# A change to a kernel

A Trainium2 kernel in raw Bass. Each change is traced through the code before it is run; then its result is given, and at the end why.

## The inputs

From the reference program:

~~~python
kernel_name = 'mk_early_fusion_d1_tok_img256_r4_ef3f9c'
~~~

The reference program's inputs, by name, type and shape:

~~~text
x: float32 [64, 64, 64, 1]
txt: float32 [64, 32, 64]
L0_tok_p_w: float32 [32, 3]
L0_tok_p_b: float32 [32]
L0_tok_fw: float32 [4, 2, 32, 32, 12, 12, 2]
L0_tok_w1_w: float32 [4, 32, 32]
L0_tok_w1_b: float32 [4, 32]
L0_tok_w2_w: float32 [4, 32, 32]
L0_tok_w2_b: float32 [4, 32]
L0_tok_q1_w: float32 [4, 32]
L0_tok_q1_b: float32 [4]
L0_tok_q2_w: float32 [1, 4]
L0_tok_q2_b: float32 [1]
L0_ffn_Wg: float32 [64, 8]
L0_ffn_bg: float32 [8]
L0_ffn_bias: float32 [8]
L0_ffn_W1: float32 [8, 64, 128]
L0_ffn_b1: float32 [8, 128]
L0_ffn_W2: float32 [8, 128, 64]
L0_ffn_b2: float32 [8, 64]
~~~

## The kernel

This version passes the check below. Parts that the changes do not touch are left out, as marked.

~~~python
from contextlib import ExitStack
import numpy as np
import concourse.bass as bass
from concourse import mybir
ALU = mybir.AluOpType
ACT = mybir.ActivationFunctionType
AX = mybir.AxisListType
F32 = mybir.dt.float32
F16 = mybir.dt.float16
P = 128
B = 64
S = 64
C = 32
L = 4
MODES = 12
KX = 2 * MODES
MID = 4
OCT = 8
NOCT = C // OCT
N = OCT * B
XP = 16
CH = MODES * B
HC = CH // 2
TXT = 32
SEQ = S + TXT
D = 64
NT = 48
E = 8
HID = 128
# ... lines 30 to 72 left out
def paced(eng, first, lo, hi, last, step):
    for k in range(first, lo):
        step(k, k % 2, k // 2)
    with eng.Fori(lo // 2, hi // 2) as i:
        for p in range(2):
            step(i * 2 + p, p, i)
    for k in range(hi, last):
        step(k, k % 2, k // 2)
def paced4(eng, lo, hi, last, step):
    for k in range(lo):
        step(k, k % 4, k // 2)
    with eng.Fori(0, (hi - lo) // 4) as i:
        for n in range(lo, lo + 4):
            step(i * 4 + n, n % 4, i * 2 + n // 2)
    for k in range(hi, last):
        step(k, k % 4, k // 2)
def wait_alone(eng, sem, value, passed):
    eng.wait_ge(sem, value)
    if not isinstance(value, int):
        eng.sem_inc(passed, 1)
def inside(k, lo, hi):
    return not isinstance(k, int) or lo <= k < hi
def operator_stage(nc, A, scratch, tokens_out):
    with ExitStack() as ctx:
        def sb(name, shape, dt=F32):
            return ctx.enter_context(nc.sbuf_tensor(name, shape, dt))
        def sem(name):
            return ctx.enter_context(nc.semaphore(name))
        TT = 5
# ... lines 102 to 104 left out
        half = sb("half", [P, XP, N])
        qacc = sb("qacc", [P, XP, N])
        zt = sb("zt", [P, MODES // 2, N])
# ... lines 108 to 143 left out
        ps = ctx.enter_context(nc.psum_tensor("ps", [P, 8, 512], F32))
# ... lines 145 to 149 left out
        def ea(g):
            return tab[:, T_EA + P * g:T_EA + P * (g + 1)]
        def by_octet(ap):
            return ap.rearrange("p (c o b) -> p o c b", c=16, o=OCT)
        def octets_of(ap):
            return ap.rearrange("p (o c b) -> p o c b", c=16, o=OCT)
# ... lines 156 to 178 left out
        NCONST = 9 + 4 * 3
        z_d, u_d, t_d, r_d = (scratch[n] for n in ("z", "u", "t", "r"))
        def prime(eng, *sems):
            for s in sems:
                eng.sem_inc(s, 1)
        block = ctx.enter_context(nc.Block())
        def layers(eng, octets, spectral, epilogue):
            spectral(0, True)
            with eng.Fori(0, L - 1) as l:
                octets(l, True)
                spectral(l + 1, False)
            octets(L - 1, False)
            epilogue()
        def in_layer(eng, main):
            main(0, True, False)
            with eng.Fori(1, NOCT - 1) as n:
                main(n, True, True)
            main(NOCT - 1, False, True)
        def register(*values):
            return not all(isinstance(v, int) for v in values)
        def new_modes_store(eng, m, j, g, new_modes, passed):
            wait_alone(eng, x_ev[j % 2], m * 3 + j // 2 + 1, passed)
            dst = new_modes[:, :, 64 * (2 * j + g):64 * (2 * j + g) + 64].rearrange("o k b -> k o b")
            eng.dma_start(dst, rr[64 * g:64 * g + 48, j % 2, :].rearrange("p (o b) -> p o b", o=OCT)
                          ).then_inc(r_st[g][j % 2], 16)
        def z_store(eng, l, c, q, h, passed):
            wait_alone(eng, zo_ev, l * MODES + c + 1, passed)
            for ri in range(2):
                row = 64 * h + 32 * ri
                eng.dma_start(z_d[c + (KX * ri + MODES * h), :, :, :].rearrange("y o b -> o y b"),
                              zo[row:row + 32, q, :].rearrange("p (y b) -> p y b", b=B)).then_inc(z_st[h][q], 16)
        A_STEPS = MODES // 2
        T_PARTS = ((0, 8), (8, 12), (12, 16))
        X_STEPS = {14: (0,), 15: (1, 2), 16: (3, 4), 17: (5,)}
# ... lines 213 to 215 left out
            def const(dst, src):
                sp.dma_start(dst, src).then_inc(const_ld, 16)
# ... lines 218 to 233 left out
            def t_store(m, n, part):
                k0, k1 = T_PARTS[part]
                wait_alone(sp, y_ev, m * XP + k1, sp_passed)
                for g in range(2):
                    for x2 in range(2):
                        row, x0 = 64 * g + 24 * x2, 4 * k0 + 2 * g + x2
                        dst = t_d[bass.ds(n * S + x0, k1 - k0, 4), :, :, :].rearrange("k r y n -> (r y) k n")
                        sp.dma_start(dst, half[row:row + 24, k0:k1, :]).then_inc(t_st[part], 16)
            def tt_load(m, n, j):
                if j == 0:
                    for stored in t_st:
                        wait_alone(sp, stored, m * 64 + 64, sp_passed)
                if j == TT or (j == 0 and (register(m) or m > 0)):
                    wait_alone(sp, x_mm, m * 6 + (1 if j == TT else 0), sp_passed)
                for ri in range(2):
                    sp.dma_start(tt[64 * ri:64 * ri + 64, j % TT, :, :],
                                 t_d[bass.ds(n * S, S), ri, 2 * j:2 * j + 2, :]).then_inc(tt_ld[j % TT], 16)
# ... lines 251 to 261 left out
                def w_load(c, q):
                    sp.dma_start(wch[:, q, :], A["fwt"][l, :, c, :]).then_inc(w_ld[q], 16)
                def rs_load(c, q):
                    for h in range(2):
                        for ri in range(2):
                            row, n = 64 * h + 32 * ri, (OCT if first else C)
                            src = r_d[0:n, KX * ri + MODES * h + c, :]
                            sp.dma_start(rs[row:row + n, q, :], src).then_inc(rs_ld[q], 16)
                def load(c, q, i):
                    if isinstance(c, int) and c < 4:
                        rs_load(c, q)
                    elif inside(c, 4, MODES):
                        wait_alone(sp, w2_mm, l * MODES + c - 3, sp_passed)
                        rs_load(c, q)
                        wait_alone(sp, mix_mm, l * MODES + c - 3, sp_passed)
                        w_load(c, q)
                    if inside(c, 4, MODES + 4):
                        z_store(sp, l, c - 4, q, 1, sp_passed)
# ... lines 280 to 285 left out
                def u_store(n, bt, src=None):
                    m = l * NOCT + n
                    wait_alone(sp, a_lo, m * MODES + 2 * bt + 2 + 1, sp_passed)
                    sp.dma_start(u_d[bass.ds(n * P, P), :, 2 * bt:2 * bt + 2, :],
                                 u[:, bt % 2, :, :, :] if src is None else src).then_inc(u_st[bt % 2], 16)
# ... lines 291 to 320 left out
                        def r_store(j):
                            new_modes_store(sp, m, j, 1, r_d[bass.ds((n - 1) * OCT, OCT)], sp_passed)
# ... lines 323 to 348 left out
            def epilogue():
                sp.wait_ge(h_ev, XP)
                for b in range(4):
                    sp.dma_start(tokens_out[:, :, b, :].rearrange("c k (a y) -> a (c k) y", y=32),
                                 half[b:b + 29:4, :, :].rearrange("p k n -> p (k n)").rearrange(
                                     "p (m y) -> p m y", y=32)).then_inc(h_st, 16)
                sp.wait_ge(h_st, 16 * 4)
            layers(sp, octets, spectral, epilogue)
        @block.gpsimd
        def _(pool):
            g_ = nc.gpsimd
            g_.memset(w1all[:, :, :], 0.0)
            g_.memset(w2all[:, :, :], 0.0)
            g_.memset(wg[:, 0, :], 0.0).then_inc(zeroed, 1)
            g_.memset(b2all[:, :, :], 0.0)
            g_.memset(peak[:, :], 0.0)
            g_.memset(ones[:, :], 1.0)
            g_.memset(zt[:, :, :], 0.0)
            g_.memset(spec[:, 0:6, :], 0.0)
            g_.memset(spec[:, 6:12, :], 0.0).then_inc(zeroed, 1)
            for j in range(6):
                new_modes_store(pool, 0, j, 0, r_d[0:OCT], pool_passed)
            def spectral(l, first):
                def step(c, q, i):
                    z_store(pool, l, c, q, 0, pool_passed)
                paced4(pool, 4, 12, MODES, step)
            def octets(l, forward):
                def zt_load(n, stored=()):
                    wait_alone(pool, a_mm, (l * NOCT + n) * MODES + 1, pool_passed)
                    pool.dma_start(zt[48:49, 0, :], A["b1w"][bass.ds(l, 1), bass.ds(n * N, N)]).then_inc(zt_ld, 16)
                    for s in stored:
                        wait_alone(pool, s, l * 96 + 96, pool_passed)
                    src = z_d[:, :, bass.ds(n * OCT, OCT), :].rearrange("k (i g) o b -> g k i (o b)", g=2)
                    for g in range(2):
                        pool.dma_start(zt[64 * g:64 * g + 48, :, :], src[g]).then_inc(zt_ld, 16)
                zt_load(0, z_st[0] + z_st[1])
                with pool.Fori(1, NOCT) as n:
                    zt_load(n)
                if forward:
                    with pool.Fori(0, NOCT) as n:
                        for j in range(6):
                            new_modes_store(pool, l * NOCT + 1 + n, j, 0, r_d[bass.ds(n * OCT, OCT)], pool_passed)
            layers(pool, octets, spectral, lambda: None)
        def forward_x_evac(on, m, j):
            eng = nc.scalar if on == 0 else nc.vector
            if j % 2 == on:
                eng.wait_ge(x_mm, m * 6 + j + 1)
                if register(m) or m > 0 or j >= 2:
                    for g in range(2):
                        eng.wait_ge(r_st[g][on], m * 48 + 16 * (j // 2))
                copy = nc.scalar.copy if on == 0 else nc.vector.tensor_copy
                copy(rr[:, on, :], ps_a[on]).then_inc(x_ev[on], 1)
# ... lines 401 to 403 left out
            def high_half(m, ky, q, to=None, banks=ps_a):
                act.wait_ge(a_mm, m * MODES + ky + 1 + 1)
                if to is None:
                    act.wait_ge(u_st[q // 2], m * 48 + ((ky - q) * 4 + 1))
                    to = u[:, q // 2, :, :, :]
                nc.scalar.activation(to[:, 0, q % 2, :], banks[ky % len(banks)], ACT.Copy, scale=scale).then_inc(a_hi, 1)
# ... lines 410 to 464 left out
            def octets(l, forward):
                act.wait_ge(scale_ok, l + 1)
                for ky in range(MODES):
                    high_half(l * NOCT, ky, ky % 4, u_first[ky // 2], ps_first)
                in_layer(act, lambda n, more, after:
                         main(l * NOCT + n + 1, l * NOCT + n, forward, more, after and forward))
                if forward:
                    for j in range(6):
                        forward_x_evac(0, l * NOCT + NOCT, j)
            def epilogue():
                act.wait_ge(qb_ok, 1)
                act.wait_ge(q_ad, (1 + L * NOCT) * XP)
                def step(k, p, i):
                    nc.scalar.activation(qacc[:, k, :], qacc[:, k, :], ACT.Relu, bias=qb[:, 0:1]).then_inc(q_act, 1)
                paced(act, 0, 0, XP, XP, step)
            layers(act, octets, spectral, epilogue)
        @block.vector
        def _(dve):
# ... lines 483 to 523 left out
            def low_half(m, ky, q, to=None, banks=ps_a):
                dve.wait_ge(a_hi, m * MODES + ky + 1 + 1)
                to = u[:, q // 2, :, :, :] if to is None else to
                v.scalar_tensor_tensor(out=to[:, 1, q % 2, :], in0=banks[ky % len(banks)], scalar=scale,
                                       in1=to[:, 0, q % 2, :], op0=ALU.mult, op1=ALU.subtract).then_inc(a_lo, 1)
# ... lines 529 to 560 left out
            def scale_of_layer(l):
                done = [0]
                def then(ins):
                    done[0] += 1
                    ins.then_inc(peak_ok, 1)
                    dve.wait_ge(peak_ok, l * 7 + done[0])
                then(v.tensor_reduce(peak[0:C, MODES:], b1t[:, bass.ds(l, 1)], AX.X, ALU.max, apply_absolute_value=True))
                then(v.tensor_reduce(scl[:, 0:1], peak[:, :], AX.X, ALU.max))
                dve.wait_ge(row_mm, l + 1)
                v.tensor_reduce(scl[0:1, 1:2], ps_a[0][0:1, 0:P], AX.X, ALU.max).then_inc(one_ok, 1)
                dve.wait_ge(all_mm, l + 1)
                then(v.tensor_scalar(scl[:, 2:3], ps_a[1][:, 0:1], 16.0, 2.0 ** -60, ALU.mult, ALU.max))
# ... lines 573 to 578 left out
            def spectral(l, first):
# ... lines 580 to 583 left out
                def step(c, q, i):
                    p = q % 2
                    if inside(c, 0, MODES):
# ... lines 587 to 590 left out
                        v.tensor_tensor(fst[:, p, :].rearrange("p (a n) -> p a n", a=2), ps_w2,
                                        spec[:, c, :].rearrange("p (a n) -> p a n", a=2), ALU.add).then_inc(f_new, 1)
                        dve.wait_ge(f_new, (l * MODES + c) * 2 + 1)
                        v.tensor_scalar(fst[:, p, 0:B], fst[:, p, 0:B],
                                        b2all[:, bass.ds(l, 1), bass.ds(c, 1)].rearrange("p l c -> p (l c)"),
                                        None, ALU.add).then_inc(f_new, 1)
                    if inside(c, 2, MODES + 2):
                        dve.wait_ge(w1_mm, l * MODES + c - 1)
# ... lines 599 to 609 left out
            def octets(l, forward):
                for ky in range(MODES):
                    low_half(l * NOCT, ky, ky % 4, u_first[ky // 2], ps_first)
                in_layer(dve, lambda n, more, after:
                         main(l * NOCT + n + 1, l * NOCT + n, forward, more, after and forward))
                if forward:
                    for j in range(6):
                        forward_x_evac(1, l * NOCT + NOCT, j)
            def epilogue():
                def step(k, p, i):
                    dve.wait_ge(q2_mm, k + 1)
                    dst = half[0:32, :, :].rearrange("p k n -> p (k n)").rearrange("p (c k y) -> p k c y", c=16, k=XP)
                    v.tensor_scalar(dst[:, bass.ds(k, 1), :, :].rearrange("p k c y -> p (k c) y"),
                                    ps_a[p][0:32, :].rearrange("p (c y) -> p c y", c=16),
                                    q2b[:, 0:1], None, ALU.add).then_inc(h_ev, 1)
                paced(dve, 0, 0, XP, XP, step)
            layers(dve, octets, spectral, epilogue)
        @block.tensor
        def _(pe):
# ... lines 629 to 641 left out
            def stage_a(m, ky, banks=ps_a):
                pe.wait_ge(a_lo, m * MODES + max(ky + 1 - len(banks), 0) + 1)
                mm(banks[ky % len(banks)], ea(ky % 2), zt[:, ky // 2, :], start=True, stop=True).then_inc(a_mm, 1)
            def forward_x(m, j, adone):
                if j < 2 and (register(adone) or adone > 0):
                    pe.wait_ge(a_lo, adone * MODES + j)
                pe.wait_ge(tt_ld[j % TT], m * (64 if j % TT == 0 else 32) + 32 * (j // TT) + 32)
                if register(m) or m > 0 or j >= 2:
                    pe.wait_ge(x_ev[j % 2], m * 3 + j // 2)
                for g in range(2):
                    last = mm(ps_a[j % 2][64 * g:64 * g + 64, :], d2, tt[:, j % TT, g, :], start=True, stop=True)
                last.then_inc(x_mm, 1)
# ... lines 654 to 694 left out
            def start_a(m, gdone):
                pe.wait_ge(zt_ld, m * (16 * 3) + 16 * 3)
                for par in range(2):
                    pe.wait_ge(x_ev[par], gdone * 3)
# ... lines 699 to 755 left out
            def epilogue():
                def step(k, p, i):
                    if not isinstance(k, int) or k >= 2:
                        pe.wait_ge(h_ev, k - 1)
                    pe.wait_ge(q_act, k + 1)
                    mm(ps_a[p][0:32, :], q2m[:, :], qacc[:, k, :], start=True, stop=True).then_inc(q2_mm, 1)
                paced(pe, 0, 2, XP, XP, step)
            layers(pe, octets, spectral, epilogue)
def token_stage(nc, A, h_d, out):
    with ExitStack() as ctx:
        def sb(name, shape, dt=F32):
            return ctx.enter_context(nc.sbuf_tensor(name, shape, dt))
        def sem(name):
            return ctx.enter_context(nc.semaphore(name))
        NG = NT // 4
        NC = NT // 8
        SCALE = 256.0
        WSCALE = 1024.0
        tok = sb("tok", [P, NT, D])
        f = sb("f", [P, NT, D])
        att = sb("att", [P, NT, D])
        tmp = sb("tmp", [P, NT, D])
        z = att
        fhl = sb("fhl", [P, 3, NT, 2, D], F16)
        x = sb("x", [P, 3, NT * P], F16)
        zt = fhl[:, 0, :, :, :].rearrange("p t c d -> p (t c d)").bitcast(F32)
# ... lines 782 to 785 left out
        st = sb("st", [P, 8, NT])
# ... lines 787 to 793 left out
        b1 = sb("b1", [P, E])
        b2 = sb("b2", [P, 2, P])
        bgb = sb("bgb", [P, 2, E])
        lg = sb("lg", [P, NT, E])
        cw = sb("cw", [P, NT, E])
        pick = sb("pick", [P, 2, NT, E])
        wt32 = sb("wt32", [P, NT * P])
# ... lines 801 to 803 left out
        ps = ctx.enter_context(nc.psum_tensor("ps_tok", [P, 8, 512], F32))
        ld, small, chain, rooted = sem("ld"), sem("small"), sem("chain"), sem("rooted")
        sp_passed = sem("sp_passed_tok")
        to_root, root_ok = sem("to_root"), sem("root_ok")
        idh_ok, split_ok = sem("idh_ok"), sem("split_ok")
        p_mm, p_ev = sem("p_mm"), [sem("p_ev0"), sem("p_ev1")]
        s_mm, exp_ok, fj_ok, pv_mm = (sem(n) for n in ("s_mm", "exp_ok", "fj_ok", "pv_mm"))
        ot_ok, ot_mm, att_ok = (sem(n) for n in ("ot_ok", "ot_mm", "att_ok"))
        z_ok, zt_mm, zt_ok, lg_mm, cw_ok, wt_mm, wt_ok = (sem(n) for n in (
            "z_ok", "zt_mm", "zt_ok", "lg_mm", "cw_ok", "wt_mm", "wt_ok"))
        h_mm, h_ok, wb_mm, hw_ok, y_mm, y_ok, yt_mm, o_ok, o_st = (sem(n) for n in (
            "th_mm", "th_ok", "wb_mm", "hw_ok", "ty_mm", "ty_ok", "yt_mm", "o_ok", "o_st"))
        N_LD, N_SMALL = 10, 11
        def prime(eng, *sems):
            for s in sems:
                eng.sem_inc(s, 1)
        block = ctx.enter_context(nc.Block())
        @block.sync
        def _(sp):
            tv = A["txt"].rearrange("b s d -> b (s d)")
            tf = tok[:, :, :].rearrange("p t d -> p (t d)")
            for b in range(4):
                sp.dma_start(tf[2 * b:2 * b + 121:8, :], h_d[:, 0:12, b, :]).then_inc(ld, 16)
                sp.dma_start(tf[2 * b + 1:2 * b + 122:8, 0:16 * D], h_d[:, 12:16, b, :]).then_inc(ld, 16)
            sp.dma_start(tf[1:P:2, 16 * D:], tv).then_inc(ld, 16)
            sp.dma_start(idt[:, :], A["table"][:, T_ID:T_ID + P]).then_inc(ld, 16)
            sp.wait_ge(rooted, 1)
            for dst, src in (
                    (self32[:, :], A["table"][:, T_SEL:T_END]),
                    (w1[0:64, 0, :, :], A["ew1"].rearrange("e c h -> c e h")),
                    (w1[64:P, 1, :, :], A["ew1"].rearrange("e c h -> c e h")),
                    (w2[:, :, :], A["ew2"].rearrange("e h c -> h e c")),
                    (wgt[0:64, 0:E], A["wg"]), (wgt[64:P, E:], A["wg"]),
                    (b1[:, :], A["eb1"]), (b2[0:E, 0, 0:D], A["eb2"]), (b2[0:E, 1, D:], A["eb2"]),
                    (bgb[:, 0, :], A["bg"]), (bgb[:, 1, :], A["bias"])):
                sp.dma_start(dst, src).then_inc(small, 16)
            ov = out.rearrange("b (r t) d -> (b r) (t d)", r=2)
            with sp.Fori(0, NC) as q:
                wait_alone(sp, o_ok, q + 1 + 1, sp_passed)
                sp.dma_start(ov[:, bass.ds(q * 8 * D, 8 * D)], tok[:, bass.ds(q * 8, 8), :].rearrange("p t d -> p (t d)")
                             ).then_inc(o_st, 16)
            sp.wait_ge(o_st, 16 * NC)
        @block.gpsimd
        def _(pool):
            g = nc.gpsimd
            g.memset(w1[:, :, :, :], 0.0)
            g.memset(wgt[:, :], 0.0)
            g.memset(b2[:, :, :], 0.0)
            g.memset(wt32[:, :], 0.0)
            g.memset(wth[:, :], 0.0).then_inc(rooted, 1)
        def wide(col, n=D):
            return col[:, :, None].broadcast_to([P, NT, n])
        @block.vector
        def _(dve):
            prime(dve, ot_ok, att_ok, hw_ok, y_ok, o_ok, p_ev[1])
            v = nc.vector
            done = [0]
            def then(ins):
                done[0] += 1
                ins.then_inc(chain, 1)
                dve.wait_ge(chain, done[0])
            n_root = [0]
            def center(src, dst):
                then(v.tensor_reduce(st[:, 0, :], src[:, :, :], AX.X, ALU.add))
                then(v.tensor_scalar(st[:, 0, :], st[:, 0, :], 1.0 / D, None, ALU.mult))
                then(v.tensor_tensor(dst[:, :, :], src[:, :, :], wide(st[:, 0, :]), ALU.subtract))
                then(v.tensor_tensor(tmp[:, :, :], dst[:, :, :], dst[:, :, :], ALU.mult))
                then(v.tensor_reduce(st[:, 1, :], tmp[:, :, :], AX.X, ALU.add))
                v.tensor_scalar(st[:, 2, :], st[:, 1, :], 1.0 / D, 1e-5, ALU.mult, ALU.add).then_inc(to_root, 1)
                n_root[0] += 1
                dve.wait_ge(root_ok, n_root[0])
                then(v.reciprocal(st[:, 3, :], st[:, 2, :]))
            dve.wait_ge(ld, 16 * N_LD)
            v.tensor_copy(idh[:, :], idt[:, :]).then_inc(idh_ok, 1)
            center(tok, f)
            then(v.tensor_tensor(st[:, 4, :], st[:, 1, :], st[:, 3, :], ALU.mult))
            then(v.tensor_scalar(st[:, 4, :], st[:, 4, :], 1e-12, None, ALU.max))
            then(v.reciprocal(st[:, 5, :], st[:, 4, :]))
            then(v.tensor_tensor(st[:, 4, :], st[:, 5, :], st[:, 3, :], ALU.mult))
            then(v.tensor_tensor(f[:, :, :], f[:, :, :], wide(st[:, 4, :]), ALU.mult))
            then(v.tensor_scalar(fhl[:, 0, :, 0, :], f[:, :, :], SCALE, None, ALU.mult))
            then(v.scalar_tensor_tensor(out=fhl[:, 0, :, 1, :], in0=f[:, :, :], scalar=SCALE, in1=fhl[:, 0, :, 0, :],
                                        op0=ALU.mult, op1=ALU.subtract))
            for c in range(2):
                v.tensor_copy(fhl[:, 1, :, c, :], fhl[:, 0, :, 0, :])
                last = v.tensor_copy(fhl[:, 2, :, c, :], fhl[:, 0, :, 1, :])
            last.then_inc(split_ok, 1)
            with dve.Fori(0, NG // 2) as i:
                dve.wait_ge(p_mm, i * 2 + 2)
                v.tensor_copy(x[:, :, bass.ds(i * 1024 + 512, 512)], ps[:, 3:6, :]).then_inc(p_ev[1], 1)
            with dve.Fori(0, NC) as ci:
                def step(j, p, i):
                    if not (isinstance(j, int) and j < 2):
                        dve.wait_ge(pv_mm, ci * NT + j - 1)
                    else:
                        dve.wait_ge(att_ok, ci + 1)
                    v.tensor_copy(fj[:, p, :], f[:, bass.ds(j, 1), :].rearrange("p t d -> p (t d)")
                                  ).then_inc(fj_ok, 1)
                paced(dve, 0, 2, NT, NT, step)
                dve.wait_ge(pv_mm, ci * NT + NT)
                v.tensor_copy(ot[:, :], ps[:, 4, :]).then_inc(ot_ok, 1)
                dve.wait_ge(ot_mm, ci + 1)
                v.tensor_copy(att[:, bass.ds(ci * 8, 8), :].rearrange("p (h s) d -> p s h d", h=2),
                              ps[:, 5, :].rearrange("p (s h d) -> p s h d", s=4, h=2)).then_inc(att_ok, 1)
            dve.wait_ge(exp_ok, NC * NT + 1)
            dve.wait_ge(att_ok, NC + 1)
            then(v.tensor_reduce(st[:, 4, :], rs[:, :, :], AX.X, ALU.add))
            then(v.reciprocal(st[:, 5, :], st[:, 4, :]))
            then(v.tensor_scalar(st[:, 5, :], st[:, 5, :], 1.0 - 0.8, None, ALU.mult))
            then(v.tensor_tensor(att[:, :, :], att[:, :, :], wide(st[:, 5, :]), ALU.mult))
            then(v.scalar_tensor_tensor(out=att[:, :, :], in0=f[:, :, :], scalar=0.8, in1=att[:, :, :],
                                        op0=ALU.mult, op1=ALU.add))
            then(v.tensor_tensor(tmp[:, :, :], att[:, :, :], att[:, :, :], ALU.mult))
            v.tensor_reduce(st[:, 1, :], tmp[:, :, :], AX.X, ALU.add).then_inc(to_root, 1)
            n_root[0] += 1
            dve.wait_ge(root_ok, n_root[0])
            then(v.tensor_scalar(st[:, 4, :], st[:, 1, :], 1e-12, None, ALU.max))
            then(v.reciprocal(st[:, 5, :], st[:, 4, :]))
            then(v.tensor_tensor(att[:, :, :], att[:, :, :], wide(st[:, 5, :]), ALU.mult))
            then(v.tensor_tensor(tok[:, :, :], tok[:, :, :], att[:, :, :], ALU.add))
            center(tok, z)
            v.tensor_tensor(z[:, :, :], z[:, :, :], wide(st[:, 3, :]), ALU.mult).then_inc(z_ok, 1)
            for i in range(NC):
                dve.wait_ge(zt_mm, i + 1)
                v.tensor_copy(zt[:, 512 * i:512 * i + 512], ps[:, i % 2, :]).then_inc(zt_ok, 1)
            dve.wait_ge(small, 16 * N_SMALL)
            then(v.tensor_tensor(bgb[:, 0, :], bgb[:, 0, :], bgb[:, 1, :], ALU.add))
            dve.wait_ge(lg_mm, 1)
            then(v.tensor_tensor(lg[:, :, :], ps[:, 2, 0:NT * E].rearrange("p (t e) -> p t e", e=E),
                                 bgb[:, 0:1, :].broadcast_to([P, NT, E]), ALU.add))
            for n in range(2):
                top = st[:, 4 + n, :]
                then(v.tensor_reduce(top, lg[:, :, :], AX.X, ALU.max))
                then(v.tensor_tensor(pick[:, n, :, :], lg[:, :, :], wide(top, E), ALU.is_equal))
                then(v.memset(st[:, 6, :], 1.0))
                for i in range(E):
                    then(v.tensor_tensor(pick[:, n, :, i], pick[:, n, :, i], st[:, 6, :], ALU.mult))
                    then(v.tensor_tensor(st[:, 6, :], st[:, 6, :], pick[:, n, :, i], ALU.subtract))
                if n == 0:
                    then(v.scalar_tensor_tensor(out=lg[:, :, :], in0=pick[:, 0, :, :], scalar=-3e38,
                                                in1=lg[:, :, :], op0=ALU.mult, op1=ALU.add))
            v.tensor_tensor(st[:, 6, :], st[:, 5, :], st[:, 4, :], ALU.subtract).then_inc(to_root, 1)
            n_root[0] += 1
            dve.wait_ge(root_ok, n_root[0])
            then(v.tensor_scalar(st[:, 0, :], st[:, 6, :], 1.0, None, ALU.add))
            then(v.reciprocal(st[:, 1, :], st[:, 0, :]))
            then(v.tensor_tensor(st[:, 2, :], st[:, 1, :], st[:, 6, :], ALU.mult))
            then(v.tensor_tensor(cw[:, :, :], pick[:, 0, :, :], wide(st[:, 1, :], E), ALU.mult))
            then(v.tensor_tensor(lg[:, :, :], pick[:, 1, :, :], wide(st[:, 2, :], E), ALU.mult))
            v.tensor_tensor(cw[:, :, :], cw[:, :, :], lg[:, :, :], ALU.add).then_inc(cw_ok, 1)
            v.tensor_copy(sel[:, :], self32[:, :]).then_inc(cw_ok, 1)
            dve.wait_ge(rooted, 1)
            for i in range(NG):
                dve.wait_ge(wt_mm, i + 1)
                cols = slice(512 * i, 512 * i + 512)
                src = ps[0:E, 3 + i % 2, :]
                v.tensor_copy(wt32[0:E, cols], src)
                then(v.tensor_scalar(wth[0:E, cols], src, WSCALE, None, ALU.mult))
                v.scalar_tensor_tensor(out=wth[32:32 + E, cols], in0=src, scalar=WSCALE, in1=wth[0:E, cols],
                                       op0=ALU.mult, op1=ALU.subtract).then_inc(wt_ok, 1)
            with dve.Fori(0, NC) as q:
                for i in range(E):
                    for par in range(2):
                        dve.wait_ge(wb_mm, q * (2 * E) + (2 * i + par + 1))
                        dve.wait_ge(h_ok, q * (2 * E) + (2 * i + par + 1) + 1)
                        if i >= 2:
                            dve.wait_ge(y_mm, q * E + (i - 1))
                        v.tensor_tensor(hw[:, i % 2, par, :], ps[:, 4 + par, :], hb[:, i % 2, par, :], ALU.mult
                                        ).then_inc(hw_ok, 1)
                dve.wait_ge(y_mm, q * E + E)
                v.tensor_copy(ot[:, :], ps[:, 6, :]).then_inc(y_ok, 1)
                dve.wait_ge(yt_mm, q + 1)
                chunk = tok[:, bass.ds(q * 8, 8), :].rearrange("p t d -> p (t d)")
                v.tensor_tensor(chunk, ps[:, 7, :], chunk, ALU.add).then_inc(o_ok, 1)
        @block.scalar
        def _(act):
            prime(act, exp_ok, h_ok, p_ev[0])
            def root(n, cols):
                act.wait_ge(to_root, n)
                nc.scalar.activation(st[:, cols, :], st[:, cols, :], ACT.Sqrt).then_inc(root_ok, 1)
            root(1, slice(1, 3))
            with act.Fori(0, NG // 2) as i:
                act.wait_ge(p_mm, i * 2 + 1)
                nc.scalar.copy(x[:, :, bass.ds(i * 1024, 512)], ps[:, 0:3, :]).then_inc(p_ev[0], 1)
            with act.Fori(0, NC) as ci:
                def step(j, p, i):
                    act.wait_ge(s_mm, ci * NT + j + 1)
                    if not (isinstance(j, int) and j < 2):
                        act.wait_ge(pv_mm, ci * NT + j - 1)
                    else:
                        act.wait_ge(ot_ok, ci + 1)
                    nc.scalar.activation(e[:, p, :], ps[:, 2 * p:2 * p + 2, :].rearrange("p a n -> p (a n)"), ACT.Exp,
                                         scale=1.0 / (SCALE * SCALE),
                                         accum_out=rs[:, bass.ds(j, 1), bass.ds(ci, 1)].rearrange("p t c -> p (t c)")
                                         ).then_inc(exp_ok, 1)
                paced(act, 0, 2, NT, NT, step)
            root(2, slice(1, 2))
            root(3, slice(1, 3))
            act.wait_ge(to_root, 4)
            nc.scalar.activation(st[:, 6, :], st[:, 6, :], ACT.Exp).then_inc(root_ok, 1)
            act.wait_ge(small, 16 * N_SMALL)
            with act.Fori(0, NC) as q:
                for i in range(E):
                    for par in range(2):
                        act.wait_ge(h_mm, q * (2 * E) + (2 * i + par + 1))
                        if i >= 2:
                            act.wait_ge(hw_ok, q * (2 * E) + (2 * i + par - 3) + 1)
                        else:
                            act.wait_ge(hw_ok, q * (2 * E) + 1)
                        nc.scalar.activation(hb[:, i % 2, par, :], ps[:, 2 * (i % 2) + par, :], ACT.Relu,
                                             bias=b1[:, i:i + 1]).then_inc(h_ok, 1)
        @block.tensor
        def _(pe):
            mm = nc.tensor.matmul
            pe.wait_ge(idh_ok, 1)
            pe.wait_ge(split_ok, 1)
            with pe.Fori(0, NG // 2) as i:
                for p in range(2):
                    pe.wait_ge(p_ev[p], i + 1)
                    for kind in range(3):
                        for t in range(4):
                            src = fhl[:, kind, bass.ds(i * 8 + (4 * p + t), 1), :, :].rearrange("p t c d -> p (t c d)")
                            last = mm(ps[:, 3 * p + kind, P * t:P * t + P], src, idh[:, :], start=True, stop=True)
                    last.then_inc(p_mm, 1)
            for p in range(2):
                pe.wait_ge(p_ev[p], NG // 2 + 1)
            with pe.Fori(0, NC) as ci:
                def step(j, p, i):
                    if inside(j, 0, NT):
                        if not (isinstance(j, int) and j < 2):
                            pe.wait_ge(exp_ok, ci * NT + j - 1 + 1)
                        else:
                            pe.wait_ge(exp_ok, ci * NT + 1)
                        for h in range(2):
                            for kind in range(2):
# ... lines 1039 to 1041 left out
                    if inside(j, 1, NT + 1):
                        pe.wait_ge(exp_ok, ci * NT + j + 1)
                        pe.wait_ge(fj_ok, ci * NT + j)
                        if isinstance(j, int) and j == 1:
                            pe.wait_ge(ot_ok, ci + 1)
                        q = 1 - p
                        for h in range(2):
# ... lines 1049 to 1051 left out
                paced(pe, 0, 2, NT, NT + 1, step)
                pe.wait_ge(ot_ok, ci + 1 + 1)
                pe.wait_ge(att_ok, ci + 1)
                for s in range(4):
                    last = nc.tensor.transpose(ps[:, 5, P * s:P * s + P], ot[:, P * s:P * s + P], idt[:, :])
                last.then_inc(ot_mm, 1)
            pe.wait_ge(z_ok, 1)
            for i in range(NC):
                if i >= 2:
                    pe.wait_ge(zt_ok, i - 1)
                for s in range(4):
                    t = 8 * i + 2 * s
                    src = z[:, t:t + 2, :].rearrange("p t d -> p (t d)")
                    last = nc.tensor.transpose(ps[:, i % 2, P * s:P * s + P], src, idt[:, :])
                last.then_inc(zt_mm, 1)
            pe.wait_ge(small, 16 * N_SMALL)
            pe.wait_ge(zt_ok, NC)
            for i in range(NT // 2):
                last = mm(ps[:, 2, 2 * E * i:2 * E * i + 2 * E], zt[:, P * i:P * i + P], wgt[:, :], start=True, stop=True)
            last.then_inc(lg_mm, 1)
            pe.wait_ge(cw_ok, 2)
            for i in range(NG):
                if i >= 2:
                    pe.wait_ge(wt_ok, i - 1)
                for s in range(4):
                    t = 8 * (i // 2) + 2 * s + i % 2
                    last = nc.tensor.transpose(ps[0:E, 3 + i % 2, P * s:P * s + P], cw[:, t, :], idt[:, :])
                last.then_inc(wt_mm, 1)
            pe.wait_ge(wt_ok, NG)
            with pe.Fori(0, NC) as q:
                def down(i):
                    for par in range(2):
                        pe.wait_ge(hw_ok, q * (2 * E) + (2 * i + par + 1) + 1)
                        last = mm(ps[64 * par:64 * par + 64, 6, :], w2[:, i, :], hw[:, i % 2, par, :],
                                  start=False, stop=(i == E - 1))
                    last.then_inc(y_mm, 1)
                for i in range(E):
                    for par in range(2):
                        if i >= 2:
                            pe.wait_ge(h_ok, q * (2 * E) + (2 * i + par - 3) + 1)
                        else:
                            pe.wait_ge(h_ok, q * (2 * E) + 1)
                        mm(ps[:, 2 * (i % 2) + par, :], w1[:, par, i, :], zt[:, bass.ds(q * 512, 512)],
                           start=True, stop=True).then_inc(h_mm, 1)
                    for par in range(2):
                        if i >= 1:
                            pe.wait_ge(hw_ok, q * (2 * E) + (2 * i + par - 1) + 1)
                        else:
                            pe.wait_ge(hw_ok, q * (2 * E) + 1)
                        mm(ps[:, 4 + par, :], sel[:, P * i:P * i + P], wth[:, bass.ds(q * 1024 + 512 * par, 512)],
                           start=True, stop=True).then_inc(wb_mm, 1)
                    if i == 0:
                        pe.wait_ge(y_ok, q + 1)
                        for par in range(2):
                            mm(ps[:, 6, :], b2[:, par, :], wt32[:, bass.ds(q * 1024 + 512 * par, 512)],
# ... lines 1107 to 1109 left out
                down(E - 1)
                pe.wait_ge(y_ok, q + 1 + 1)
                pe.wait_ge(o_ok, q + 1)
                for s in range(4):
                    last = nc.tensor.transpose(ps[:, 7, P * s:P * s + P], ot[:, P * s:P * s + P], idt[:, :])
                last.then_inc(yt_mm, 1)
def build_kernel(nc, A, out):
    scratch = {
        "z": nc.dram_tensor("modes_scratch", [2 * KX, MODES, C, B], F32).ap(),
        "r": nc.dram_tensor("new_modes_scratch", [C, 2 * KX, CH], F32).ap(),
        "u": nc.dram_tensor("inverse_scratch", [NOCT * P, 2, MODES, N], F16).ap(),
        "t": nc.dram_tensor("forward_scratch", [NOCT * S, 2, MODES, N], F32).ap(),
    }
    h_d = nc.dram_tensor("h_scratch", [16, XP, 4, 4 * S], F32).ap()
    operator_stage(nc, A, scratch, h_d)
    token_stage(nc, A, h_d, out)
def kernel(**inputs):
    import concourse.bacc as _bacc
    from concourse.bass_utils import run_bass_kernel_spmd as _run
    def get(name):
        return np.asarray(inputs[name])
    def tok(name):
        return get("L0_tok_" + name)
    pw, pb, fw = tok("p_w"), tok("p_b"), tok("fw")
    by_mode = fw.transpose(0, 1, 2, 4, 5, 6, 3)
    arrays = {
# ... lines 1136 to 1145 left out
        "q1b": np.tile(np.repeat(tok("q1_b"), 4), 8)[:, None],
        "q2c": np.tile(np.repeat(tok("q2_w")[0], 4), 8)[:, None],
# ... lines 1148 to 1161 left out
    A = {name[3:]: nc.dram_tensor(name, a.shape, mybir.dt.from_np(a.dtype), kind="ExternalInput").ap()
         for name, a in arrays.items()}
    out = nc.dram_tensor("out_dram", (B, SEQ, D), F32, kind="ExternalOutput").ap()
# ... lines 1165 to 1168 left out
~~~

## The check

Each version is built for the chip and then run in the instruction-level simulator with its race detector on. The run must end, and the outputs must be finite and agree with the reference within bounds. A version can fail by a data race, a semaphore race, a deadlock, NaN or inf, wrong values, a read of memory that it has not written, or a refusal by the build. The simulator fills memory that was never written with NaN and refuses most reads of bytes that still belong to an earlier tile. The race detector takes semaphore waits and drains, with what follows from them, as order. Queue order serves between TensorE's matmuls and transposes, except in the row-tile case below; on another engine it does not order a compute instruction's write after an earlier compute instruction's read, whatever the distance. It also counts as data races, when nothing orders them, two engines on one PSUM bank and 32-partition quadrant, reads included; two matmuls from different row tiles of one tiling mode into one bank and quadrant; and two Pool instructions in which different Q7 cores both read or both write the same 16 partitions, the cores being counted from each operand's start partition. A wait on an engine's compute instruction covers its earlier compute instructions. Most reads of SBUF or PSUM bytes last written under another tensor's name are refused, padding included.

## Change 1, to the kernel above

~~~diff
--- before.py
+++ after.py
@@ -768,6 +768,7 @@
         def sem(name):
             return ctx.enter_context(nc.semaphore(name))
         NG = NT // 4
+        HALVES = slice(0, NT // 2), slice(NT // 2, NT)
         NC = NT // 8
         SCALE = 256.0
         WSCALE = 1024.0
@@ -794,6 +795,7 @@
         b1 = sb("b1", [P, E])
         b2 = sb("b2", [P, 2, P])
         bgb = sb("bgb", [P, 2, E])
+        order = sb("order", [P, E])
         lg = sb("lg", [P, NT, E])
         cw = sb("cw", [P, NT, E])
         pick = sb("pick", [P, 2, NT, E])
@@ -805,6 +807,7 @@
         ld, small, chain, rooted = sem("ld"), sem("small"), sem("chain"), sem("rooted")
         sp_passed = sem("sp_passed_tok")
         to_root, root_ok = sem("to_root"), sem("root_ok")
+        to_square, square_ok = sem("to_square"), sem("square_ok")
         idh_ok, split_ok = sem("idh_ok"), sem("split_ok")
         p_mm, p_ev = sem("p_mm"), [sem("p_ev0"), sem("p_ev1")]
         s_mm, exp_ok, fj_ok, pv_mm = (sem(n) for n in ("s_mm", "exp_ok", "fj_ok", "pv_mm"))
@@ -852,10 +855,10 @@
             g.memset(wt32[:, :], 0.0)
             g.memset(wth[:, :], 0.0).then_inc(rooted, 1)
         def wide(col, n=D):
-            return col[:, :, None].broadcast_to([P, NT, n])
+            return col[:, :, None].broadcast_to([P, col.shape[1], n])
         @block.vector
         def _(dve):
-            prime(dve, ot_ok, att_ok, hw_ok, y_ok, o_ok, p_ev[1])
+            prime(dve, ot_ok, att_ok, hw_ok, y_ok, o_ok)
             v = nc.vector
             done = [0]
             def then(ins):
@@ -863,32 +866,46 @@
                 ins.then_inc(chain, 1)
                 dve.wait_ge(chain, done[0])
             n_root = [0]
-            def center(src, dst):
-                then(v.tensor_reduce(st[:, 0, :], src[:, :, :], AX.X, ALU.add))
-                then(v.tensor_scalar(st[:, 0, :], st[:, 0, :], 1.0 / D, None, ALU.mult))
-                then(v.tensor_tensor(dst[:, :, :], src[:, :, :], wide(st[:, 0, :]), ALU.subtract))
-                then(v.tensor_tensor(tmp[:, :, :], dst[:, :, :], dst[:, :, :], ALU.mult))
-                then(v.tensor_reduce(st[:, 1, :], tmp[:, :, :], AX.X, ALU.add))
-                v.tensor_scalar(st[:, 2, :], st[:, 1, :], 1.0 / D, 1e-5, ALU.mult, ALU.add).then_inc(to_root, 1)
+            def root(ins):
                 n_root[0] += 1
-                dve.wait_ge(root_ok, n_root[0])
-                then(v.reciprocal(st[:, 3, :], st[:, 2, :]))
+                ins.then_inc(to_root, 1)
+            def center(src, dst, T):
+                then(v.tensor_reduce(st[:, 0, T], src[:, T, :], AX.X, ALU.add))
+                then(v.tensor_scalar(st[:, 0, T], st[:, 0, T], 1.0 / D, None, ALU.mult))
+                v.tensor_tensor(dst[:, T, :], src[:, T, :], wide(st[:, 0, T]), ALU.subtract).then_inc(to_square, 1)
+            n_square = [0]
+            def squares(T):
+                n_square[0] += 1
+                dve.wait_ge(square_ok, n_square[0])
+                return v.tensor_reduce(st[:, 1, T], tmp[:, T, :], AX.X, ALU.add)
+            def variance(T):
+                then(squares(T))
+                root(v.tensor_scalar(st[:, 2, T], st[:, 1, T], 1.0 / D, 1e-5, ALU.mult, ALU.add))
             dve.wait_ge(ld, 16 * N_LD)
             v.tensor_copy(idh[:, :], idt[:, :]).then_inc(idh_ok, 1)
-            center(tok, f)
-            then(v.tensor_tensor(st[:, 4, :], st[:, 1, :], st[:, 3, :], ALU.mult))
-            then(v.tensor_scalar(st[:, 4, :], st[:, 4, :], 1e-12, None, ALU.max))
-            then(v.reciprocal(st[:, 5, :], st[:, 4, :]))
-            then(v.tensor_tensor(st[:, 4, :], st[:, 5, :], st[:, 3, :], ALU.mult))
-            then(v.tensor_tensor(f[:, :, :], f[:, :, :], wide(st[:, 4, :]), ALU.mult))
-            then(v.tensor_scalar(fhl[:, 0, :, 0, :], f[:, :, :], SCALE, None, ALU.mult))
-            then(v.scalar_tensor_tensor(out=fhl[:, 0, :, 1, :], in0=f[:, :, :], scalar=SCALE, in1=fhl[:, 0, :, 0, :],
-                                        op0=ALU.mult, op1=ALU.subtract))
-            for c in range(2):
-                v.tensor_copy(fhl[:, 1, :, c, :], fhl[:, 0, :, 0, :])
-                last = v.tensor_copy(fhl[:, 2, :, c, :], fhl[:, 0, :, 1, :])
-            last.then_inc(split_ok, 1)
-            with dve.Fori(0, NG // 2) as i:
+            for T in HALVES:
+                center(tok, f, T)
+            for T in HALVES:
+                variance(T)
+            for half, T in enumerate(HALVES):
+                dve.wait_ge(root_ok, half + 1)
+                then(v.reciprocal(st[:, 3, T], st[:, 2, T]))
+                then(v.tensor_tensor(st[:, 4, T], st[:, 1, T], st[:, 3, T], ALU.mult))
+                then(v.tensor_scalar(st[:, 4, T], st[:, 4, T], 1e-12, None, ALU.max))
+                then(v.reciprocal(st[:, 5, T], st[:, 4, T]))
+                then(v.tensor_tensor(st[:, 4, T], st[:, 5, T], st[:, 3, T], ALU.mult))
+                then(v.tensor_tensor(f[:, T, :], f[:, T, :], wide(st[:, 4, T]), ALU.mult))
+                then(v.tensor_scalar(fhl[:, 0, T, 0, :], f[:, T, :], SCALE, None, ALU.mult))
+                for c in range(2):
+                    v.tensor_copy(fhl[:, 1, T, c, :], fhl[:, 0, T, 0, :])
+                then(v.scalar_tensor_tensor(out=fhl[:, 0, T, 1, :], in0=f[:, T, :], scalar=SCALE,
+                                            in1=fhl[:, 0, T, 0, :], op0=ALU.mult, op1=ALU.subtract))
+                for c in range(2):
+                    last = v.tensor_copy(fhl[:, 2, T, c, :], fhl[:, 0, T, 1, :])
+                last.then_inc(split_ok, 1)
+            for i in range(E):
+                v.memset(order[:, i:i + 1], float(E - i))
+            with dve.Fori(NG // 4, NG // 2) as i:
                 dve.wait_ge(p_mm, i * 2 + 2)
                 v.tensor_copy(x[:, :, bass.ds(i * 1024 + 512, 512)], ps[:, 3:6, :]).then_inc(p_ev[1], 1)
             with dve.Fori(0, NC) as ci:
@@ -910,20 +927,26 @@
             then(v.tensor_reduce(st[:, 4, :], rs[:, :, :], AX.X, ALU.add))
             then(v.reciprocal(st[:, 5, :], st[:, 4, :]))
             then(v.tensor_scalar(st[:, 5, :], st[:, 5, :], 1.0 - 0.8, None, ALU.mult))
-            then(v.tensor_tensor(att[:, :, :], att[:, :, :], wide(st[:, 5, :]), ALU.mult))
-            then(v.scalar_tensor_tensor(out=att[:, :, :], in0=f[:, :, :], scalar=0.8, in1=att[:, :, :],
-                                        op0=ALU.mult, op1=ALU.add))
-            then(v.tensor_tensor(tmp[:, :, :], att[:, :, :], att[:, :, :], ALU.mult))
-            v.tensor_reduce(st[:, 1, :], tmp[:, :, :], AX.X, ALU.add).then_inc(to_root, 1)
-            n_root[0] += 1
-            dve.wait_ge(root_ok, n_root[0])
-            then(v.tensor_scalar(st[:, 4, :], st[:, 1, :], 1e-12, None, ALU.max))
-            then(v.reciprocal(st[:, 5, :], st[:, 4, :]))
-            then(v.tensor_tensor(att[:, :, :], att[:, :, :], wide(st[:, 5, :]), ALU.mult))
-            then(v.tensor_tensor(tok[:, :, :], tok[:, :, :], att[:, :, :], ALU.add))
-            center(tok, z)
-            v.tensor_tensor(z[:, :, :], z[:, :, :], wide(st[:, 3, :]), ALU.mult).then_inc(z_ok, 1)
-            for i in range(NC):
+            for T in HALVES:
+                then(v.tensor_tensor(att[:, T, :], att[:, T, :], wide(st[:, 5, T]), ALU.mult))
+                v.scalar_tensor_tensor(out=att[:, T, :], in0=f[:, T, :], scalar=0.8, in1=att[:, T, :],
+                                       op0=ALU.mult, op1=ALU.add).then_inc(to_square, 1)
+            for T in HALVES:
+                root(squares(T))
+            for half, T in enumerate(HALVES):
+                dve.wait_ge(root_ok, 2 + half + 1)
+                then(v.tensor_scalar(st[:, 4, T], st[:, 1, T], 1e-12, None, ALU.max))
+                then(v.reciprocal(st[:, 5, T], st[:, 4, T]))
+                then(v.tensor_tensor(att[:, T, :], att[:, T, :], wide(st[:, 5, T]), ALU.mult))
+                then(v.tensor_tensor(tok[:, T, :], tok[:, T, :], att[:, T, :], ALU.add))
+                center(tok, z, T)
+            for T in HALVES:
+                variance(T)
+            for half, T in enumerate(HALVES):
+                dve.wait_ge(root_ok, 4 + half + 1)
+                then(v.reciprocal(st[:, 3, T], st[:, 2, T]))
+                v.tensor_tensor(z[:, T, :], z[:, T, :], wide(st[:, 3, T]), ALU.mult).then_inc(z_ok, 1)
+            for i in range(NC // 2, NC):
                 dve.wait_ge(zt_mm, i + 1)
                 v.tensor_copy(zt[:, 512 * i:512 * i + 512], ps[:, i % 2, :]).then_inc(zt_ok, 1)
             dve.wait_ge(small, 16 * N_SMALL)
@@ -935,15 +958,14 @@
                 top = st[:, 4 + n, :]
                 then(v.tensor_reduce(top, lg[:, :, :], AX.X, ALU.max))
                 then(v.tensor_tensor(pick[:, n, :, :], lg[:, :, :], wide(top, E), ALU.is_equal))
-                then(v.memset(st[:, 6, :], 1.0))
-                for i in range(E):
-                    then(v.tensor_tensor(pick[:, n, :, i], pick[:, n, :, i], st[:, 6, :], ALU.mult))
-                    then(v.tensor_tensor(st[:, 6, :], st[:, 6, :], pick[:, n, :, i], ALU.subtract))
+                then(v.tensor_tensor(pick[:, n, :, :], pick[:, n, :, :], order[:, None, :].broadcast_to([P, NT, E]),
+                                     ALU.mult))
+                then(v.tensor_reduce(st[:, 6, :], pick[:, n, :, :], AX.X, ALU.max))
+                then(v.tensor_tensor(pick[:, n, :, :], pick[:, n, :, :], wide(st[:, 6, :], E), ALU.is_equal))
                 if n == 0:
                     then(v.scalar_tensor_tensor(out=lg[:, :, :], in0=pick[:, 0, :, :], scalar=-3e38,
                                                 in1=lg[:, :, :], op0=ALU.mult, op1=ALU.add))
-            v.tensor_tensor(st[:, 6, :], st[:, 5, :], st[:, 4, :], ALU.subtract).then_inc(to_root, 1)
-            n_root[0] += 1
+            root(v.tensor_tensor(st[:, 6, :], st[:, 5, :], st[:, 4, :], ALU.subtract))
             dve.wait_ge(root_ok, n_root[0])
             then(v.tensor_scalar(st[:, 0, :], st[:, 6, :], 1.0, None, ALU.add))
             then(v.reciprocal(st[:, 1, :], st[:, 0, :]))
@@ -977,12 +999,22 @@
                 v.tensor_tensor(chunk, ps[:, 7, :], chunk, ALU.add).then_inc(o_ok, 1)
         @block.scalar
         def _(act):
-            prime(act, exp_ok, h_ok, p_ev[0])
-            def root(n, cols):
+            prime(act, exp_ok, h_ok, *p_ev)
+            def root(n, cols, T):
                 act.wait_ge(to_root, n)
-                nc.scalar.activation(st[:, cols, :], st[:, cols, :], ACT.Sqrt).then_inc(root_ok, 1)
-            root(1, slice(1, 3))
-            with act.Fori(0, NG // 2) as i:
+                nc.scalar.activation(st[:, cols, T], st[:, cols, T], ACT.Sqrt).then_inc(root_ok, 1)
+            def square(n, src, T):
+                act.wait_ge(to_square, n)
+                nc.scalar.activation(tmp[:, T, :], src[:, T, :], ACT.Square).then_inc(square_ok, 1)
+            for half, T in enumerate(HALVES):
+                square(half + 1, f, T)
+            for half, T in enumerate(HALVES):
+                root(half + 1, slice(1, 3), T)
+            with act.Fori(0, NG // 4) as i:
+                for p in range(2):
+                    act.wait_ge(p_mm, i * 2 + p + 1)
+                    nc.scalar.copy(x[:, :, bass.ds(i * 1024 + 512 * p, 512)], ps[:, 3 * p:3 * p + 3, :]).then_inc(p_ev[p], 1)
+            with act.Fori(NG // 4, NG // 2) as i:
                 act.wait_ge(p_mm, i * 2 + 1)
                 nc.scalar.copy(x[:, :, bass.ds(i * 1024, 512)], ps[:, 0:3, :]).then_inc(p_ev[0], 1)
             with act.Fori(0, NC) as ci:
@@ -997,9 +1029,15 @@
                                          accum_out=rs[:, bass.ds(j, 1), bass.ds(ci, 1)].rearrange("p t c -> p (t c)")
                                          ).then_inc(exp_ok, 1)
                 paced(act, 0, 2, NT, NT, step)
-            root(2, slice(1, 2))
-            root(3, slice(1, 3))
-            act.wait_ge(to_root, 4)
+            for src, cols, before in ((att, slice(1, 2), 2), (z, slice(1, 3), 4)):
+                for half, T in enumerate(HALVES):
+                    square(before + half + 1, src, T)
+                for half, T in enumerate(HALVES):
+                    root(before + half + 1, cols, T)
+            for i in range(NC // 2):
+                act.wait_ge(zt_mm, i + 1)
+                nc.scalar.copy(zt[:, 512 * i:512 * i + 512], ps[:, i % 2, :]).then_inc(zt_ok, 1)
+            act.wait_ge(to_root, 7)
             nc.scalar.activation(st[:, 6, :], st[:, 6, :], ACT.Exp).then_inc(root_ok, 1)
             act.wait_ge(small, 16 * N_SMALL)
             with act.Fori(0, NC) as q:
@@ -1016,8 +1054,7 @@
         def _(pe):
             mm = nc.tensor.matmul
             pe.wait_ge(idh_ok, 1)
-            pe.wait_ge(split_ok, 1)
-            with pe.Fori(0, NG // 2) as i:
+            def transposes(i):
                 for p in range(2):
                     pe.wait_ge(p_ev[p], i + 1)
                     for kind in range(3):
@@ -1025,6 +1062,10 @@
                             src = fhl[:, kind, bass.ds(i * 8 + (4 * p + t), 1), :, :].rearrange("p t c d -> p (t c d)")
                             last = mm(ps[:, 3 * p + kind, P * t:P * t + P], src, idh[:, :], start=True, stop=True)
                     last.then_inc(p_mm, 1)
+            for half in range(2):
+                pe.wait_ge(split_ok, half + 1)
+                with pe.Fori(NG // 4 * half, NG // 4 * (half + 1)) as i:
+                    transposes(i)
             for p in range(2):
                 pe.wait_ge(p_ev[p], NG // 2 + 1)
             with pe.Fori(0, NC) as ci:
@@ -1055,8 +1096,8 @@
                 for s in range(4):
                     last = nc.tensor.transpose(ps[:, 5, P * s:P * s + P], ot[:, P * s:P * s + P], idt[:, :])
                 last.then_inc(ot_mm, 1)
-            pe.wait_ge(z_ok, 1)
             for i in range(NC):
+                pe.wait_ge(z_ok, i // (NC // 2) + 1)
                 if i >= 2:
                     pe.wait_ge(zt_ok, i - 1)
                 for s in range(4):
~~~

### Trace

1. The hunks, in order.
   - `HALVES` gives token slices 0:24 and 24:48 (NT = 48).
   - `order` is a new [P, 8] F32 SBUF tensor, 32 bytes per partition.
   - `to_square` and `square_ok` are new semaphores.
   - `wide` takes its middle size from `col`.
   - The DVE `prime` loses `p_ev[1]`; the ACT `prime` now takes both `p_ev`.
   - `center`, `squares`, `variance` and `root` work per half, with squares moved to ACT (`tmp`, `st`, `f`).
   - `fhl` is built per half, `split_ok` reaching 2.
   - The DVE evacuation of banks 3 to 5 runs only for i = 3..5; ACT takes both parities for i = 0..2.
   - The att/z normalisation is halved; `z_ok` reaches 2.
   - DVE copies `zt` chunks 3..5 and ACT chunks 0..2, both incrementing `zt_ok`.
   - The tie-break uses `order`; the Exp waits for `to_root` 7.
   - PE runs `transposes` in two loops and waits `z_ok` at `i // 3 + 1`.

2. Small items. `order` is written by eight DVE memsets under its own name, and first read after many `then` waits on the same engine. Those waits cover the earlier DVE instructions, so the bytes are ready. The operands are SBUF F32 on DVE, which is legal, and 32 bytes is small growth. `wide(st[:, 0, T])` has shape [P, 24, 64], matching `src[:, T, :]`; `wide(top, E)` keeps [P, 48, 8].

3. First centring. DVE increments `to_square` to 1 and 2 after writing `f` per half. ACT runs `square(1)`, `square(2)`, then `root(1)`, `root(2)`. DVE `variance(T0)` waits `square_ok` 1 and increments `to_root` to 1; `variance(T1)` waits 2 and makes `to_root` 2. Could ACT's order deadlock? Both squares need only the centres, which DVE issues before either variance, so each wait is met. ACT's Sqrt touches rows 1:3 of its own half, whose writers precede `to_root`. The later DVE write of `f[:, T, :]` follows `root_ok`, which ACT gives after its squares have read `f`. This place holds.

4. `fhl` per half. `fhl[:, 0, T, 0, :]` is closed by `then` before the copies into kind 1; the low part is closed by `then` before the copies into kind 2. `split_ok` sits on the last copy, and a wait on it covers the earlier DVE ones. PE's first loop has i = 0..2, with index `i * 8 + 4 * p + t` from 0 to 23, exactly the first half. i = 3..5 gives 24 to 47, after `split_ok` 2. Disjoint and ordered.

5. `p_ev[1]` now has two incrementing engines. Can a wait be met by the wrong one? ACT primes 1 and adds three (i = 0..2) to reach 4. DVE's first copy waits `p_mm >= 3 * 2 + 2` = 8. PE reaches `p_mm` 8 only after its i = 3 wait `p_ev[1] >= 4`, which needs all of ACT's increments. So the DVE increments come strictly afterwards, reaching 7, and the final wait for 7 is met. `p_ev[0]` stays with ACT: 1 + 6 = 7. The handover is serialised here.

6. att/z section. `to_square` 3, 4 come from att and 5, 6 from z; `square_ok` runs 3 to 6 in the same order. `to_root` 3, 4 then 5, 6, then 7 for the Exp; DVE waits `root_ok` at 3, 4, 5, 6 and `n_root[0]` = 7. ACT's squares for z overwrite `tmp` halves only after `to_square` 5 or 6. DVE issued those increments after waiting `root_ok` 3 or 4, so its reduce of that half of `tmp` was already complete. No cycle: ACT's `root(4)` needs only the reduces issued before DVE's wait for `root_ok` 3.

7. Tie-break. The picks, 0 or 1, are multiplied by 8, 7, ..., 1; the maximum marks the first tied expert, and `is_equal` returns 1 only there, since zeros never equal a positive maximum. The values match the removed loop's. Each step is closed by `then`.

8. `zt` chunks, PE side. For i = 0..5 PE waits `z_ok >= i // 3 + 1`, and for i >= 2 `zt_ok >= i - 1`: i = 2 needs 1, i = 3 needs 2, i = 4 needs 3, i = 5 needs 4. It writes bank `i % 2` and increments `zt_mm`. Chunk i = 4 overwrites bank 0, last holding chunk 2, so the 3 is meant to say that chunk 2 has been copied out.

9. Who can supply that 3? ACT copies chunks 0, 1, 2 after `zt_mm` 1, 2, 3. DVE copies chunk 3 after `zt_mm` 4. PE's i = 3 transposes needed `zt_ok >= 2` and `z_ok >= 2`: ACT's chunks 0 and 1, and DVE's second half of z. Does anything there follow ACT's chunk 2 copy? `z_ok` 2 rests on `root_ok` 6, which ACT issues before all its `zt` copies. `zt_mm` 4 rests on PE's i = 3 transposes and what they needed, not on ACT's chunk 2 copy. DVE's loop `for i in range(NC // 2, NC)` has no wait on ACT past `root_ok` 6.

10. So after `zt_ok` = 2 the third increment can be ACT's for chunk 2 or DVE's for chunk 3; the two are unordered. The wait `pe.wait_ge(zt_ok, i - 1)` at i = 4, value 3, can be met by either. If DVE's arrives first, PE writes bank 0 while ACT may still be reading chunk 2 there, a bank conflict following from the same hole. In the old code all increments came from DVE in order, so 3 meant chunk 2. Unlike `p_ev[1]` in step 5, PE's i = 3 wait does not ask for all of ACT's three increments. The i = 5 wait for 4 inherits the fault: DVE's chunks 3 and 4 with ACT's first two could make 4.

11. Remaining places. `zt` aliases `fhl` kind 0; ACT's writes follow `zt_mm`, long after PE's reads of `fhl`, so they are ordered. `pe.wait_ge(zt_ok, NC)` needs all six increments and is sound. Bank 0 and 1 use before i = 0 is ordered through `z_ok`, `root_ok` and ACT's earlier exponentials. The omitted parts of `step` are not touched here.

12. The forecast. The one fault is the shared `zt_ok`: increments from ACT and DVE without order between them, and a wait for 3 that either can complete. It exists in the dependence structure whatever the timing. The bank 0 overwrite is its possible consequence and depends on which increment lands first. A semaphore race is the expected first report.

Verdict before the run: it fails with a semaphore race (chance of passing: 5 in 100).

### Result

The version failed with a semaphore race.

~~~text
SemaphoreRace: DVE (I-9827) increments semaphore 202:zt_ok from 3 to 4 and is not ordered after PE (I-10862)'s wait for it >= 3, which can be met by Activation (I-10225) (incremented it to 3) and also by this update: on hardware the wait may pass after either.
~~~

## Trying a fix

Step 10 found this: DVE (I-9827) taking zt_ok (202) from 3 to 4 against PE (I-10862) waiting for 3, which Activation (I-10225) can also meet. DVE's increments must follow ACT's three. One DVE wait before its copy loop orders both the waits for 3 and for 4.

~~~diff
--- before.py
+++ after.py
@@ -947,4 +947,5 @@
                 then(v.reciprocal(st[:, 3, T], st[:, 2, T]))
                 v.tensor_tensor(z[:, T, :], z[:, T, :], wide(st[:, 3, T]), ALU.mult).then_inc(z_ok, 1)
+            dve.wait_ge(zt_ok, NC // 2)
             for i in range(NC // 2, NC):
                 dve.wait_ge(zt_mm, i + 1)
~~~

With NC = 6 the new wait asks for 3, which only ACT can supply before DVE's first increment. DVE's increments then follow those counted by PE's wait for 3, and the wait for 4 needs chunk 3's copy. No deadlock: ACT's three copies need zt_mm 1 to 3, and PE reaches those with ACT's first increment alone. The totals stay at 6. The remaining risk is a second fault in the halved normalisation that this report hid. Chance of passing: 90 in 100.

The patched version passed the check.

The run confirms that the new DVE wait cures the fault and that the forecast's hidden second fault did not show; the patched version was not run on a chip. The patch adds more order than the data need: DVE's copy of chunk 3 from bank 1 can no longer overlap ACT's copy of chunk 2 from bank 0. The split of the copies stays, and no other printed place needs mending.

## Why change 1 failed

The deciding rule, from the message and the check, is that a wait is a semaphore race when an update could meet it in place of one that it counted, and is ordered neither after the wait nor after the counted increments. In the kernel before the change only DVE incremented `zt_ok`, in chunk order, so 3 meant chunk 2.

The result on a chip could be wrong (not run): if DVE's increment came first, PE could write bank 0 while ACT reads it or before ACT has read it. The Trainium skill's PSUM page says such a collision raises `PSUM_COLLISION` and spoils the read; an overwrite before the read loses chunk 2.

The trace in hindsight. The forecast was right; steps 9 and 10 decided it. The wait for 4 at i = 5 is open to two sets of increments as well, but every set of four includes DVE's chunk 3, since ACT has only three, so bank 1 is already copied out there. In the patched version DVE's increments follow all of ACT's, so 4 means chunks 0 to 3. The handover of `p_ev[1]` in step 5 stays in the patched version, which passed.

To carry over. When a change splits one engine's in-order increments of a semaphore between two engines, check for each wait that every increment it did not count is ordered after the wait or after the increments it counted. For the wait for 3 on `zt_ok`, DVE's chunk 3 increment was ordered after neither; DVE's increments of `p_ev[1]` all follow ACT's last one.
